# A change to a kernel

A Trainium2 kernel in raw Bass. Each change is traced through the code before it is run; then its result is given, and at the end why.

## The inputs

The reference program's inputs, by name, type and shape:

~~~text
x: float32 [8192, 128]
adj: float32 [8192, 8192]
L0_gnn_gcn_w: float32 [128, 128]
L0_gnn_gcn_b: float32 [128]
L0_gnn_ln_g: float32 [128]
L0_gnn_ln_b: float32 [128]
L0_gnn_w_in: float32 [128, 512]
L0_gnn_conv_w: float32 [256, 4]
L0_gnn_conv_b: float32 [256]
L0_gnn_w_xp: float32 [256, 40]
L0_gnn_w_dt: float32 [8, 256]
L0_gnn_b_dt: float32 [256]
L0_gnn_A_log: float32 [256, 16]
L0_gnn_D_skip: float32 [256]
L0_gnn_w_out: float32 [256, 128]
L0_ffn_W_ih: float32 [512, 128]
L0_ffn_W_hh: float32 [512, 128]
L0_ffn_b_ih: float32 [512]
L0_ffn_b_hh: float32 [512]
L0_ffn_W_lin: float32 [2, 128]
L0_ffn_b_lin: float32 [2]
L0_ffn_fw_att: float32 [1, 128]
L0_ffn_bw_att: float32 [1, 128]
~~~

## The kernel

This version passes the check below. Parts that the changes do not touch are left out, as marked.

~~~python
from contextlib import ExitStack
import numpy as np
import concourse.bass as bass
from concourse import mybir
N = 8192
D = 128
P = 128
CH = 512
NC = N // CH
BLK = N // P
PB = 4
PIECES = BLK // PB
RING = 4
XG = 16
GB = BLK // XG
DIRECT = NC - 3
DI = 256
HV = DI // P
DS = 16
TAPS = 4
HALO = TAPS - 1
DR = 8
BC = 2 * DS
XPW = 3 * BC + DR
SEG = 32
WARM = 32
NSEG = N // SEG
SPC = CH // SEG
HS = NSEG // 2
BG = 2
EPS = 1e-5
TOL = 2.0 ** -21
LN_EXP = "natural_log_exp_and_others"
PARTS = 3
WSIZE = dict(gcn=D, w_in=2 * DI, w_xp=HV * XPW, w_dt=DI, w_out=HV * D, w_ih=4 * D, w_hh=4 * D)
WOFF, _o = {}, 0
for _n, _s in WSIZE.items():
    WOFF[_n] = _o
    _o += _s
WTOT = _o
VSIZE = dict(gcn_b=1, ln_g=1, ln_b=1, conv_b=HV, conv_w=HV * TAPS, b_dt=HV, d_skip=HV, fw=1, bw=1,
             a_log=HV * DS, w_lin=2, b_lin=2, go_ih=2, go_hh=2)
VOFF, _o = {}, 0
for _n, _s in VSIZE.items():
    VOFF[_n] = _o
    _o += _s
VTOT = _o
SHARED = [("gcn", 0, "pre"), ("mean", 1, "pre"), ("var", 2, "pre"), ("out", 3, "post"),
# ... lines 49 to 51 left out
PRE_STEPS = sum(s[2] == "pre" for s in SHARED)
POST_STEPS = sum(s[2] == "post" for s in SHARED)
def shared_index(step, k, pre, post):
    if isinstance(k, int):
        before = PRE_STEPS * (min(k, NC + 1) - 1) + POST_STEPS * max(0, k - 3)
    else:
        before = (PRE_STEPS + POST_STEPS) * k - (PRE_STEPS + 3 * POST_STEPS)
    names = [s[0] for s in SHARED if (pre and s[2] == "pre") or (post and s[2] == "post")]
    return before + names.index(step)
def drains(k):
    return isinstance(k, int) and k >= NC
def planned(k, s, stage):
    late = dict(pre=8, post=3)[stage]
    if not drains(k) or s < late:
        return s
    return None if s == late else s - 1
def wait(eng, sem, value):
    if not (isinstance(value, int) and value <= 0):
        eng.wait_ge(sem, value)
def build(nc, adj_t, x_rows, x_t, weights, vectors, lstm_bias, out_t):
    F32, BF, I32 = mybir.dt.float32, mybir.dt.bfloat16, mybir.dt.int32
    ALU, ACT, AX = mybir.AluOpType, mybir.ActivationFunctionType, mybir.AxisListType
    x1_dram = nc.dram_tensor("x1_scratch", (NC, P, CH), F32, kind="Internal").ap()
    xl_dram = nc.dram_tensor("xl_scratch", (NC, P, CH), F32, kind="Internal").ap()
    ctx = ExitStack()
    with ctx:
        def sb(name, shape, dt=F32):
            return ctx.enter_context(nc.sbuf_tensor(name, shape, dt))
        def sem(name):
            return ctx.enter_context(nc.semaphore(name))
# ... lines 82 to 85 left out
        xls = ring[:, :].rearrange("p (c t) -> p c t", c=NC)
        w_sb = sb("w_sb", [P, WTOT])
        v_sb = sb("v_sb", [P, VTOT])
        sel = sb("sel", [PARTS * BC, BC * P], BF)
        mean_w = sb("mean_w", [P, P])
        ones_w = sb("ones_w", [P, P])
        eps = sb("eps", [P, 1])
        a_neg = sb("a_neg", [P, HV * DS])
        negbw = sb("negbw", [P, 1])
        go_bias = sb("go_bias", [P, 2])
        bc_parts = [sb(f"bc_parts{i}", [PARTS * BC, CH], BF) for i in range(2)]
        bc_mid = sb("bc_mid", [PARTS * BC, CH], BF)
        hstate = sb("hstate", [P, DS * HV])
        bias_in = sb("bias_in", [PARTS * BC, 2 * P])
        bias_mid = sb("bias_mid", [PARTS * BC, P], BF)
        bias_w = sb("bias_w", [PARTS * BC, P], BF)
        flag = sb("flag", [1, 1], I32)
        WORK = 29 * 1024 + 512
        work = sb("work", [P, WORK])
        at = [0]
        def carve(n):
            a = at[0]
            at[0] += n
            assert at[0] <= WORK, at[0]
            return work[:, a:a + n]
        def halves(ap):
            return ap.rearrange("p (h t) -> p h t", h=HV)
# ... lines 113 to 141 left out
        tg_c_half = tg_c.rearrange("p (k b s) -> p b k s", k=2, b=2)
        c_st = tg_c[:, NSEG:2 * NSEG]
        sg = [carve(3 * HS) for _ in range(2)]
# ... lines 145 to 149 left out
        alive = carve(1)
        passes = carve(1)
        wlin = carve(P)
        tie = carve(1)
        bw_total = carve(1)
        fin_all = ring[:, 0:N]
        bias_cols = sel[:, :].rearrange("p (n m) -> p n m", m=P)[:, 0:BG, 0:HS]
        def W(name, lo=0, hi=None):
            o = WOFF[name]
            return w_sb[:, o + lo:o + (WSIZE[name] if hi is None else hi)]
        def V(name, i=0):
            return v_sb[:, VOFF[name] + i:VOFF[name] + i + 1]
        bank = [ctx.enter_context(nc.psum_tensor(f"bank{i}", [P, CH], F32)) for i in range(8)]
        mixed, shared = bank[0], bank[2]
        da = [bank[1][:, :], bank[7][:, :]]
        da_drain = [[xh[:, (4 + HV * i + h) * CH:(5 + HV * i + h) * CH] for h in range(HV)] for i in range(2)]
        y_bank = [bank[0], bank[7]]
        ident = xh[:, CH:CH + P]
        c_sb = [xh[:, (2 + i) * CH:(3 + i) * CH] for i in range(2)]
        b_bank = [bank[3], bank[4]]
        c_bank = [bank[5], bank[6]]
        gates = [[bank[0], bank[1]], [bank[2], bank[3]]]
        count_ps = bank[4]
        l_bank = [bank[5], bank[6]]
        def sems(names):
            return [sem(n) for n in names.split()]
        consts_in, bias_loaded = sems("consts_in bias_loaded")
        consts_ready, sel_ready, init_done, bias_ready = sems("consts_ready sel_ready init_done bias_ready")
        x_in = [sem(f"x_in{i}") for i in range(XG)]
        adj_in = [sem(f"adj_in{i}") for i in range(RING)]
        xt_in = [sem(f"xt_in{i}") for i in range(2)]
        row_sum, row_mean, row_centred, row_sq = sems("row_sum row_mean row_centred row_sq")
        row_var, row_ln, row_rstd, xn_ready = sems("row_var row_ln row_rstd xn_ready")
        adj_used, mixed_copied = sems("adj_used mixed_copied")
# ... lines 184 to 190 left out
        scan_done, state_saved, hc_done, y_added = sems("scan_done state_saved hc_done y_added")
        c_copied, y_summed, ident_ready = sems("c_copied y_summed ident_ready")
        skip_ready, y_skip, y_ready = sems("skip_ready y_skip y_ready")
        x1_stored, psq_ready, prstd_ready = sems("x1_stored psq_ready prstd_ready")
        xl_ready, xl_stored, xls_in = sems("xl_ready xl_stored xls_in")
        lstm_init, guess_ready, gates_ready = sems("lstm_init guess_ready gates_ready")
        sg_ready, ig_fc_ready = sems("sg_ready ig_fc_ready")
        cell_ready, tc_ready, hid_ready = sems("cell_ready tc_ready hid_ready")
        agree_ready, agree_sum, flag_ready = sems("agree_ready agree_sum flag_ready")
        flag_seen, check_step = sems("flag_seen check_step")
        logit_ready, wsel_ready, inc_set, inc_ready = sems("logit_ready wsel_ready inc_set inc_ready")
        carry_ready, h2_ready, fwd_done, inc_bw_ready = sems("carry_ready h2_ready fwd_done inc_bw_ready")
        bwd_done, total_ready, x1_in, out_ready, out_done = sems("bwd_done total_ready x1_in out_ready out_done")
        block = ctx.enter_context(nc.Block())
        def iterations(eng, step):
            def flags(k):
                return k < NC, 1 <= k <= NC, 2 <= k <= NC + 1, 3 <= k <= NC + 2
            for k in range(4):
                step(k, k % 2, *flags(k))
            with eng.Fori(4, NC - 1, 2) as k:
                step(k, 0, True, True, True, True)
                step(k + 1, 1, True, True, True, True)
            for k in range(NC, NC + 3):
                step(k, k % 2, *flags(k))
        def by_chunk(eng, step):
            for c in range(2):
                step(c, c)
            with eng.Fori(2, NC - 1, 2) as c:
                step(c, 0)
                step(c + 1, 1)
        def make_xl(eng, ops, k):
            eng.wait_ge(prstd_ready, k - 2)
            if isinstance(k, int) and k - 3 >= DIRECT:
                dest = xls[:, k - 3, :]
                eng.wait_ge(adj_used, PIECES * NC)
            else:
                dest = xlc
                wait(eng, xl_stored, 16 * (k - 3))
            ops.tensor_tensor(out=dest.rearrange("p (t s) -> p s t", s=SPC), in0=xd.rearrange("p (s t) -> p s t", s=SPC),
                              in1=prs.rearrange("p (s t) -> p s t", s=SPC), op=ALU.mult).then_inc(xl_ready, 1)
        @block.sync
        def _(sp):
            def load_x(g):
                cols = slice(g * GB * D, (g + 1) * GB * D)
                sp.dma_start(xh[:, cols], x_rows[:, cols]).then_inc(x_in[g], 16)
            for g in range(2):
                load_x(g)
            def step(k, par, adj, pre, scan, post):
                if post:
                    wait(sp, x1_stored, 16 * (k - 4))
                    sp.dma_start(xt[1 - par], x_t[k - 3]).then_inc(xt_in[1 - par], 16)
                if adj:
                    for j in range(PIECES):
                        r = j % RING
                        wait(sp, adj_used, PIECES * k + (j - RING + 1))
                        sp.dma_start(ring[:, r * PB * CH:(r + 1) * PB * CH],
                                     adj_t[k, :, j * PB * CH:(j + 1) * PB * CH]).then_inc(adj_in[r], 16)
                        if isinstance(k, int) and k == 0:
                            if j + 2 < XG:
                                load_x(j + 2)
                            if j == PIECES - 1:
                                sp.dma_start(w_sb[:, :], weights).then_inc(consts_in, 16)
                                sp.dma_start(v_sb[:, :], vectors).then_inc(consts_in, 16)
            iterations(sp, step)
            sp.wait_ge(adj_used, PIECES * NC)
            sp.wait_ge(xl_stored, 16 * DIRECT)
            sp.dma_start(xls[:, 0:DIRECT, :], xl_dram[0:DIRECT].rearrange("c p t -> p c t")).then_inc(xls_in, 16)
            sp.wait_ge(x1_stored, 16 * NC)
            sp.wait_ge(xl_ready, NC)
            sp.dma_start(x1_all.rearrange("p (c t) -> p c t", c=NC), x1_dram.rearrange("c p t -> p c t")).then_inc(x1_in, 16)
            for i in range(NC):
                sp.wait_ge(out_ready, i + 1)
                sp.dma_start(out_t[i], fin_all[:, i * CH:(i + 1) * CH]).then_inc(out_done, 16)
            sp.wait_ge(out_done, 16 * NC)
        @block.tensor
        def _(pe):
            def step(k, par, adj, pre, scan, post):
                if isinstance(k, int) and k == 1:
                    pe.wait_ge(consts_in, 32)
                    pe.wait_ge(consts_ready, 1)
                    pe.wait_ge(sel_ready, 4)
                cs = k - 2
                def shared_step(name):
                    i = shared_index(name, k, pre, post)
                    wait(pe, shared_read, i)
                    out = shared[:, :]
                    if name == "gcn":
                        pe.wait_ge(mixed_copied, k)
                        ins = [(W("gcn"), m1)]
                    elif name == "mean":
# ... lines 281 to 304 left out
                    for n, (a, b) in enumerate(ins):
                        last = nc.tensor.matmul(out, a, b, start=(n == 0), stop=(n == len(ins) - 1))
                    last.then_inc(shared_written, 1)
                def spread(bank_, used, ready, row, n):
                    if used is not None:
                        wait(pe, used, DS * cs + (n - 1))
                    nc.tensor.matmul(bank_[n % 2][:, :], sel[:, row * P:(row + 1) * P],
                                     bc_parts[par][:, :], start=True, stop=True).then_inc(ready, 1)
                def spread_c(n):
                    if drains(k) and (cs > NC - 2 or n >= 2):
                        pe.wait_ge(c_copied, DS * (cs - (NC - 2)) + (n - 1))
                        spread(c_bank, None, c_ready, DS + n, n)
                    else:
                        spread(c_bank, hc_done, c_ready, DS + n, n)
                def mid_slot(s):
                    shared_steps(s, 0.5)
                    if scan and s > 0:
                        spread_c(s)
                def state_sum(n, c):
                    if n == 0:
                        pe.wait_ge(mixed_copied, NC)
                        pe.wait_ge(ident_ready, 2)
                        pe.wait_ge(y_skip, k - 2)
                    pe.wait_ge(hc_done, DS * c + n + 1)
                    for h in range(HV):
                        last = nc.tensor.matmul(y_bank[h][:, :], ident, hc[n % 2][:, h, :], start=(n == 0),
                                                stop=(n == DS - 1))
                    last.then_inc(y_summed, 1)
                def shared_steps(s, part):
                    for name, slot, stage in SHARED:
                        now = planned(k, s, stage)
                        if now is not None and slot == now + part and (pre if stage == "pre" else post):
                            shared_step(name)
                for s in range(16):
# ... lines 339 to 347 left out
                    if adj:
# ... lines 349 to 355 left out
                        for b in range(PB):
# ... lines 357 to 360 left out
                            last = nc.tensor.matmul(mixed[:, :], xn[:, j, :], a, start=(j == 0), stop=(j == BLK - 1))
                        last.then_inc(adj_used, 1)
                    else:
                        mid_slot(s)
                        if s < 2 and drains(k - 1):
                            state_sum(DS - 2 + s, cs - 1)
                        if scan and s >= 2:
                            state_sum(s - 2, cs)
            iterations(pe, step)
            pe.wait_ge(bias_ready, 1)
            pe.wait_ge(lstm_init, 2)
            pe.wait_ge(xls_in, 16)
            pass_no = pe.alloc_register("pe_pass")
            go_on = pe.alloc_register("pe_go")
            pe.reg_mov(pass_no, 0)
            pe.reg_mov(go_on, 1)
            def input_part(t, tau_par, b, alone=False):
                g = gates[b][tau_par]
                nc.tensor.matmul(g[:, 0:BG * HS], bias_w[:, :], bias_cols, start=True, stop=False, skip_group_check=True)
                for q in range(4):
                    last = nc.tensor.matmul(g[:, q * HS:(q + 1) * HS], W("w_ih", q * D, (q + 1) * D),
                                     xls[:, b * (NC // 2):(b + 1) * (NC // 2), bass.ds(t * SPC, SPC)],
                                     start=False, stop=alone and q == 3, skip_group_check=True)
                if alone:
                    last.then_inc(gates_ready, 1)
            def hidden_part(t, tau_par, b, done):
                g = gates[b][tau_par]
                wait(pe, hid_ready, done)
                for q in range(4):
                    last = nc.tensor.matmul(g[:, q * HS:(q + 1) * HS], W("w_hh", q * D, (q + 1) * D),
                                            hs[:, t, b * HS:(b + 1) * HS],
                                            start=False, stop=(q == 3), skip_group_check=True)
                last.then_inc(gates_ready, 1)
            def two_steps(t, done, first, last_pair, from_zero=False):
                for e in range(2):
                    for b in range(2):
                        if not (from_zero and e == 0):
                            hidden_part(t + e, e, b, 0 if first and e == 0 else done + 2 * (t + e) + (b - 1))
                        if not (last_pair and e == 1):
                            input_part(t + e + 1, 1 - e, b)
            def run_steps(begin, done, from_zero=False):
                for b in range(2):
                    if from_zero and b == 1:
                        pe.wait_ge(xl_ready, NC)
                    input_part(begin, 0, b, from_zero)
                two_steps(begin, done, True, False, from_zero)
                with pe.Fori(begin + 2, SEG - 3, 2) as t:
                    two_steps(t, done, False, False)
                two_steps(SEG - 2, done, False, True)
            run_steps(SEG - WARM, -2 * (SEG - WARM), from_zero=True)
            pe.wait_ge(guess_ready, 1)
            with pe.While(lambda: pe.snap(go_on)):
                pn = pe.snap(pass_no)
                run_steps(0, 2 * SEG * pn + 2 * WARM)
                pe.wait_ge(agree_ready, pn + 1)
                nc.tensor.matmul(count_ps[:, 0:1], ones_w[:, :], agree, start=True, stop=True).then_inc(agree_sum, 1)
                pe.wait_ge(flag_ready, pn + 1)
                pe.sem_inc(flag_seen, 1)
# ... lines 419 to 421 left out
            def chunk(i, q):
                wait(pe, wsel_ready, i - 1)
                nc.tensor.matmul(l_bank[q][:, :], wlin, hs[:, 1:SEG + 1, bass.ds(i * SPC, SPC)],
                                 start=True, stop=True).then_inc(logit_ready, 1)
            by_chunk(pe, chunk)
        @block.scalar
        def _(act):
            act.dma_start(bias_in[0:4, :], lstm_bias).then_inc(bias_loaded, 16)
            act.dma_start(bias_in[32:36, :], lstm_bias).then_inc(bias_loaded, 16)
            act.dma_start(bias_in[64:68, :], lstm_bias).then_inc(bias_loaded, 16)
            act.preload_act_table_set(LN_EXP)
            act.wait_ge(consts_ready, 1)
            for g in range(XG):
                blk = slice(GB * g, GB * g + GB)
                act.wait_ge(row_centred, g + 1)
                if g:
# ... lines 438 to 440 left out
                nc.scalar.activation(stat[:, 2, blk], stat[:, 1, blk], ACT.Ln,
                                     bias=eps[:, :], scale=1.0 / D).then_inc(row_ln, 1)
                act.wait_ge(row_ln, g + 1)
                nc.scalar.activation(stat[:, 3, blk], stat[:, 2, blk], ACT.Exp,
                                     scale=-0.5).then_inc(row_rstd, 1)
            act.wait_ge(consts_in, 32)
            o = VOFF["a_log"]
            nc.scalar.activation(a_neg[:, :], v_sb[:, o:o + HV * DS], ACT.Exp).then_inc(init_done, 1)
            def step(k, par, adj, pre, scan, post):
                cs, q = k - 2, 1 - par
                def written(name):
                    act.wait_ge(shared_written, shared_index(name, k, pre, post) + 1)
# ... lines 453 to 510 left out
                def post_part(s):
# ... lines 512 to 521 left out
                    if s == 7:
                        written("pvar")
                        nc.scalar.activation(prs, shared[:, :], ACT.Ln, bias=eps[:, :]).then_inc(shared_read, 1)
                        act.wait_ge(shared_read, shared_index("pvar", k, pre, post) + 1)
                        nc.scalar.activation(prs, prs, ACT.Exp, scale=-0.5).then_inc(prstd_ready, 1)
                    if s == 12:
                        if not (isinstance(k, int) and k - 3 >= DIRECT):
                            act.wait_ge(xl_ready, k - 2)
                            act.dma_start(xl_dram[k - 3], xlc).then_inc(xl_stored, 16)
                def copy_c(n):
                    act.wait_ge(c_ready, DS * cs + n + 1)
                    act.wait_ge(adj_used, PIECES * NC)
                    act.wait_ge(hc_done, DS * cs + (n - 1))
                    nc.scalar.activation(c_sb[n % 2], c_bank[n % 2][:, :], ACT.Copy).then_inc(c_copied, 1)
                for s in range(16):
                    if scan and drains(k) and s >= 1:
                        copy_c(s - 1)
                    if pre and s == 0:
                        act.wait_ge(adj_used, PIECES * k)
                        nc.scalar.activation(m1, mixed[:, :], ACT.Copy).then_inc(mixed_copied, 1)
                    if scan:
                        if s == 0:
                            act.wait_ge(dt_ready, cs + 1)
                        for h in range(HV):
                            if drains(k):
                                act.wait_ge(scan_done, HV * DS * cs + (HV * (s - 2) + h + 1))
                            else:
# ... lines 549 to 554 left out
                        post_part(planned(k, s, "post"))
                if scan and drains(k):
                    copy_c(DS - 1)
            iterations(act, step)
            act.preload_act_table_set("sigmoid_and_others")
            act.wait_ge(lstm_init, 2)
            act.wait_ge(bias_ready, 2)
            pass_no = act.alloc_register("act_pass")
            go_on = act.alloc_register("act_go")
            act.reg_mov(pass_no, 0)
            act.reg_mov(go_on, 1)
            def run_steps(begin, base):
                with act.Fori(begin, SEG - 1, 2) as t:
                    for e in range(2):
                        for b in range(2):
                            done = base + 2 * t + (2 * e + b + 1)
                            g = gates[b][e]
                            act.wait_ge(gates_ready, done)
                            nc.scalar.activation(tg_c_half[:, b, 0, :], g[:, 2 * HS:3 * HS], ACT.Tanh, bias=go_bias[:, 0:1])
                            nc.scalar.activation(sg[b][:, 0:2 * HS], g[:, 0:2 * HS], ACT.Sigmoid).then_inc(sg_ready, 1)
                            nc.scalar.activation(sg[b][:, 2 * HS:3 * HS], g[:, 3 * HS:4 * HS], ACT.Sigmoid,
                                                 bias=go_bias[:, 1:2])
                            act.wait_ge(cell_ready, done)
                            nc.scalar.activation(tc[b], c_st[:, b * HS:(b + 1) * HS], ACT.Tanh).then_inc(tc_ready, 1)
            run_steps(SEG - WARM, -2 * (SEG - WARM))
            with act.While(lambda: act.snap(go_on)):
                pn = act.snap(pass_no)
                run_steps(0, 2 * SEG * pn + 2 * WARM)
# ... lines 583 to 586 left out
            def scaled_sum(i, q):
                act.wait_ge(inc_ready, i + 1)
                wait(act, bwd_done, i - 1)
                nc.scalar.activation(inc_bw[q], inc[q][:, 1:CH + 1], ACT.Copy, scale=negbw[:, :]).then_inc(inc_bw_ready, 1)
            def chunk(i, q):
                wait(act, fwd_done, i - 1)
                nc.scalar.activation(h2[q].rearrange("p (s t) -> p t s", s=SPC),
                                     hs[:, 1:SEG + 1, bass.ds(i * SPC, SPC)], ACT.Copy, scale=2.0).then_inc(h2_ready, 1)
                if not (isinstance(i, int) and i == 0):
                    scaled_sum(i - 1, 1 - q)
# ... lines 597 to 600 left out
        def _(pool):
            nc.gpsimd.memset(sel[:, :], 0.0).then_inc(sel_ready, 1)
            view = sel[:, :].rearrange("p (n m) -> p n m", m=P)
            for g in range(PARTS):
                pool.wait_ge(sel_ready, g + 1)
                nc.gpsimd.affine_select(out=view, in_=view, compare_op=ALU.not_equal, fill=1.0, base=-BC * g,
                                        pattern=[[-1, BC], [0, P]], channel_multiplier=1).then_inc(sel_ready, 1)
            pool.wait_ge(consts_in, 32)
            def step(k, par, adj, pre, scan, post):
                cs, q = k - 2, 1 - par
                def pre_part(s):
                    if drains(k):
                        return
                    if s == 12:
                        pool.wait_ge(log_dt, k)
                        pool.wait_ge(rem_dt, k)
                        nc.gpsimd.tensor_tensor(out=wb, in0=wd, in1=wb, op=ALU.subtract).then_inc(sum_dt, 1)
                    if s == 13:
                        pool.wait_ge(sum_dt, k)
                        pool.wait_ge(pos_dt, HV * k)
                        nc.gpsimd.tensor_tensor(out=dt[q], in0=wa, in1=wb, op=ALU.add).then_inc(dt_ready, 1)
                    if s == 14:
                        pool.wait_ge(dt_ready, k)
                        nc.gpsimd.tensor_tensor(out=dtu[q], in0=dt[q], in1=u[q], op=ALU.mult).then_inc(dtu_ready, 1)
                def post_part(s):
                    if s == 0 and not drains(k):
                        pool.wait_ge(y_added, (DS - 1) * (k - 2))
                        pool.wait_ge(skip_ready, k - 2)
                        nc.gpsimd.tensor_tensor(out=yv, in0=yv, in1=acc, op=ALU.add).then_inc(y_skip, 1)
                        pool.wait_ge(y_skip, k - 2)
                        pool.wait_ge(sz_ready, k - 2)
                        nc.gpsimd.tensor_tensor(out=yv, in0=yv, in1=sz[q], op=ALU.mult).then_inc(y_ready, 1)
                    if s == 8 and not (isinstance(k, int) and k == NC + 2):
                        make_xl(pool, nc.gpsimd, k)
                def add(n):
                    pool.wait_ge(hc_done, DS * cs + n + 1)
                    if n > 1:
                        pool.wait_ge(y_added, (DS - 1) * cs + (n - 1))
                    nc.gpsimd.tensor_tensor(out=acc, in0=hc[0] if n == 1 else acc, in1=hc[n % 2],
                                            op=ALU.add).then_inc(y_added, 1)
                def make_hc(n):
                    pool.wait_ge(c_copied, DS * (cs - (NC - 2)) + n + 1)
                    pool.wait_ge(scan_done, HV * DS * cs + HV * (n + 1))
                    if n < 2:
                        pool.wait_ge(y_added, (DS - 1) * (NC - 2))
                    wait(pool, y_summed, DS * (cs - (NC - 2)) + (n - 1))
                    nc.gpsimd.tensor_tensor(out=hc[n % 2], in0=hb[n % 2],
                                            in1=c_sb[n % 2].unsqueeze(1).broadcast_to([P, HV, CH]),
                                            op=ALU.mult).then_inc(hc_done, 1)
                if drains(k) and k == NC:
                    pool.wait_ge(adj_used, PIECES * NC)
                    nc.gpsimd.memset(ident, 0.0).then_inc(ident_ready, 1)
                    pool.wait_ge(ident_ready, 1)
                    nc.gpsimd.affine_select(out=ident, in_=ident, compare_op=ALU.not_equal, fill=1.0, base=0,
                                            pattern=[[-1, P]], channel_multiplier=1).then_inc(ident_ready, 1)
                for s in range(16):
                    if post and s == 0:
                        post_part(s)
                    if scan and drains(k):
                        make_hc(s)
                    elif scan and s >= 2:
                        add(s - 1)
                    if pre:
                        pre_part(s)
                    if post and s > 0:
                        post_part(planned(k, s, "post"))
                if scan and not drains(k):
                    add(DS - 1)
            iterations(pool, step)
            def chunk(i, q):
                o = fin_all[:, bass.ds(i * CH, CH)]
                pool.wait_ge(fwd_done, i + 1)
                pool.wait_ge(inc_bw_ready, i + 1)
                nc.gpsimd.tensor_tensor(out=o, in0=inc_bw[q], in1=o, op=ALU.add).then_inc(bwd_done, 1)
            by_chunk(pool, chunk)
        @block.vector
        def _(dve):
# ... lines 678 to 682 left out
            def blocks(g):
                return slice(GB * g, GB * g + GB)
            def spread(k, g):
                return stat[:, k, blocks(g)].unsqueeze(2).broadcast_to([P, GB, D])
            def centre(g):
                dve.wait_ge(x_in[g], 16)
                nc.vector.reduce_sum(stat[:, 0, blocks(g)], xn[:, blocks(g), :], axis=AX.X).then_inc(row_sum, 1)
                dve.wait_ge(row_sum, g + 1)
                nc.vector.tensor_scalar(stat[:, 0, blocks(g)], stat[:, 0, blocks(g)], 1.0 / D, None, ALU.mult).then_inc(row_mean, 1)
                dve.wait_ge(row_mean, g + 1)
                nc.vector.tensor_tensor(out=xn[:, blocks(g), :], in0=xn[:, blocks(g), :], in1=spread(0, g),
                                        op=ALU.subtract).then_inc(row_centred, 1)
            centre(0)
            for g in range(XG):
                dve.wait_ge(row_sq, g + 1)
                nc.vector.reduce_sum(stat[:, 1, blocks(g)], sq_rows, axis=AX.X).then_inc(row_var, 1)
                if 0 < g < XG - 1:
                    centre(g + 1)
                dve.wait_ge(row_rstd, g + 1)
                nc.vector.tensor_tensor(out=xn[:, blocks(g), :], in0=xn[:, blocks(g), :], in1=spread(3, g),
                                        op=ALU.mult).then_inc(xn_ready, 1)
                if g == 0:
                    centre(1)
            dve.wait_ge(init_done, 1)
            nc.vector.tensor_scalar(a_neg[:, :], a_neg[:, :], -1.0, None, ALU.mult).then_inc(init_done, 1)
            nc.vector.tensor_scalar(negbw[:, :], V("bw"), -1.0, None, ALU.mult)
            nc.vector.memset(bias_w[:, :], 0.0).then_inc(bias_ready, 1)
            dve.wait_ge(bias_loaded, 48)
            n = [0]
            def link(ins):
                n[0] += 1
                ins.then_inc(check_step, 1)
                dve.wait_ge(check_step, n[0])
            for i in range(2):
                nc.vector.tensor_tensor(out=go_bias[:, i:i + 1], in0=V("go_ih", i), in1=V("go_hh", i), op=ALU.add)
            full, tail = bias_in[:, 0:P], bias_in[:, P:2 * P]
            for i in range(PARTS):
                r = slice(32 * i, 32 * i + 4)
                link(nc.vector.tensor_tensor(out=full[r], in0=full[r], in1=tail[r], op=ALU.add))
                link(nc.vector.tensor_copy(bias_mid[r, :], full[r]))
                for _ in range(i):
                    link(nc.vector.tensor_tensor(out=full[r], in0=full[r], in1=bias_mid[r, :], op=ALU.subtract))
                    link(nc.vector.tensor_copy(bias_mid[r, :], full[r]))
                if i == 0:
                    dve.wait_ge(bias_ready, 1)
                link(nc.vector.tensor_copy(bias_w[r, :], bias_mid[r, :]))
            dve.sem_inc(bias_ready, 1)
            def step(k, par, adj, pre, scan, post):
                cs, q = k - 2, 1 - par
                def written(name):
                    dve.wait_ge(shared_written, shared_index(name, k, pre, post) + 1)
                def side_part(slot):
                    s, t = planned(k, slot, "pre"), planned(k, slot, "post")
# ... lines 736 to 740 left out
                    if pre and s == 1:
                        written("mean")
                        nc.vector.tensor_tensor(out=ht, in0=ht, in1=shared[:, :], op=ALU.subtract).then_inc(shared_read, 1)
                    if post and t == 3:
                        written("out")
# ... lines 746 to 804 left out
                def both(ap):
                    return ap[:, :].unsqueeze(1).broadcast_to([P, HV, CH])
                def make_dbu(n):
                    dve.wait_ge(b_ready, DS * cs + n + 1)
                    wait(dve, scan_done, HV * (DS * cs + n - 1) if isinstance(cs, int) else HV * DS * cs + HV * (n - 1))
                    nc.vector.tensor_tensor(out=dbu[n % 2], in0=dtu[par], in1=both(b_bank[n % 2]),
                                            op=ALU.mult).then_inc(dbu_done, 1)
                def make_hc(n):
                    dve.wait_ge(c_ready, DS * cs + n + 1)
                    dve.wait_ge(scan_done, HV * DS * cs + HV * (n + 1))
                    wait(dve, y_added, (DS - 1) * cs + (max(n - 2, 1) if n >= 2 else n - 1))
                    nc.vector.tensor_tensor(out=hc[n % 2], in0=hb[n % 2], in1=both(c_bank[n % 2]),
                                            op=ALU.mult).then_inc(hc_done, 1)
                    save_state(n)
                def save_state(n):
                    nc.vector.tensor_copy(hstate[:, HV * n:HV * n + HV], hb[n % 2][:, :, CH - 1]).then_inc(state_saved, 1)
                def after_scan(n):
                    if drains(k):
                        dve.wait_ge(scan_done, HV * DS * cs + HV * (n + 1))
                        save_state(n)
                    else:
                        make_hc(n)
# ... lines 827 to 834 left out
                    nc.vector.tensor_tensor(out=tie, in0=V("b_lin", 0), in1=V("b_lin", 1), op=ALU.subtract)
                    nc.vector.memset(c_st, 0.0).then_inc(lstm_init, 1)
                    dve.wait_ge(lstm_init, 1)
                    nc.vector.tensor_tensor(out=wlin, in0=V("w_lin", 1).broadcast_to([P, P]),
                                            in1=V("w_lin", 0).broadcast_to([P, P]), op=ALU.subtract).then_inc(lstm_init, 1)
# ... lines 840 to 871 left out
            def run_steps(begin, base):
                with dve.Fori(begin, SEG) as t:
                    for b in range(2):
                        seg = slice(b * HS, (b + 1) * HS)
                        done = base + 2 * t + (b + 1)
                        dve.wait_ge(sg_ready, done)
                        nc.vector.tensor_tensor(out=ig_fc[b].rearrange("p (k s) -> p k s", k=2),
                                                in0=sg[b][:, 0:2 * HS].rearrange("p (k s) -> p k s", k=2),
                                                in1=tg_c_half[:, b], op=ALU.mult).then_inc(ig_fc_ready, 1)
                        dve.wait_ge(ig_fc_ready, done)
                        nc.vector.tensor_tensor(out=c_st[:, seg], in0=ig_fc[b][:, 0:HS], in1=ig_fc[b][:, HS:2 * HS],
                                                op=ALU.add).then_inc(cell_ready, 1)
                        dve.wait_ge(tc_ready, done)
                        nc.vector.tensor_tensor(out=hs[:, t + 1, seg], in0=sg[b][:, 2 * HS:3 * HS], in1=tc[b],
                                                op=ALU.mult).then_inc(hid_ready, 1)
# ... lines 887 to 893 left out
            with dve.While(lambda: dve.snap(go_on)):
# ... lines 895 to 898 left out
                def then(ins):
                    k[0] += 1
                    ins.then_inc(check_step, 1)
                    dve.wait_ge(check_step, base + k[0])
                dve.wait_ge(hid_ready, 2 * SEG * pn + 2 * (WARM + SEG))
                E = NSEG - 1
# ... lines 905 to 946 left out
            def add_forward(i, q):
                dve.wait_ge(h2_ready, i + 1)
                dve.wait_ge(carry_ready, i + 1)
                dve.wait_ge(inc_ready, i + 1)
                nc.vector.scalar_tensor_tensor(out=fin_all[:, bass.ds(i * CH, CH)], in0=inc[q][:, 0:CH], scalar=V("fw"),
                                               in1=h2[q], op0=ALU.mult, op1=ALU.add).then_inc(fwd_done, 1)
# ... lines 953 to 958 left out
            for i in range(NC):
                o = fin_all[:, i * CH:(i + 1) * CH]
                dve.wait_ge(bwd_done, i + 1)
                nc.vector.scalar_tensor_tensor(out=o, in0=o, scalar=bw_total, in1=x1_all[:, i * CH:(i + 1) * CH],
                                               op0=ALU.add, op1=ALU.add).then_inc(out_ready, 1)
_INS = ["adj_t", "x_rows", "x_t", "weights", "vectors", "lstm_bias"]
def kernel(**inputs):
    import concourse.bacc as bacc
    from concourse.bass_utils import run_bass_kernel_spmd
    a = {k: np.asarray(v) for k, v in inputs.items()}
    g, f = "L0_gnn_", "L0_ffn_"
    x, adj = a["x"], a["adj"]
    def gate_rows(b):
        return b.reshape(4, D)
    def by_half(v):
        v = v.reshape(HV, P, -1)
        return np.concatenate([v[h] for h in range(HV)], axis=1)
    w_xp = a[g + "w_xp"]
    w_xp = np.concatenate([w_xp[:, DR:]] * PARTS + [w_xp[:, :DR]], axis=1)
    w_dt = np.zeros((P, DI), np.float32)
    w_dt[PARTS * BC:XPW] = a[g + "w_dt"]
    weights = np.concatenate([a[g + "gcn_w"], a[g + "w_in"], by_half(w_xp), w_dt, by_half(a[g + "w_out"]),
                              a[f + "W_ih"].T, a[f + "W_hh"].T], axis=1)
    def col(v):
        return v.reshape(P, 1)
    vectors = np.concatenate([col(a[g + "gcn_b"]), col(a[g + "ln_g"]), col(a[g + "ln_b"]), by_half(a[g + "conv_b"]),
                              by_half(a[g + "conv_w"]), by_half(a[g + "b_dt"]), by_half(a[g + "D_skip"]),
                              col(a[f + "fw_att"]), col(a[f + "bw_att"]), by_half(a[g + "A_log"]),
                              a[f + "W_lin"].T, np.broadcast_to(a[f + "b_lin"], (P, 2)),
                              gate_rows(a[f + "b_ih"])[2:].T, gate_rows(a[f + "b_hh"])[2:].T], axis=1)
    arrays = dict(
        adj_t=adj.reshape(NC, CH, P, BLK).transpose(0, 2, 3, 1).reshape(NC, P, BLK * CH),
        x_rows=x.reshape(P, BLK * D),
        x_t=x.reshape(NC, CH, D).transpose(0, 2, 1),
        weights=weights, vectors=vectors,
        lstm_bias=np.concatenate([gate_rows(a[f + "b_ih"]), gate_rows(a[f + "b_hh"])], axis=1),
    )
    arrays = {k: np.ascontiguousarray(v) for k, v in arrays.items()}
    nc = bacc.Bacc("TRN2", target_bir_lowering=False, num_devices=1)
    args = [nc.dram_tensor(n, arrays[n].shape, mybir.dt.from_np(arrays[n].dtype), kind="ExternalInput").ap() for n in _INS]
    out = nc.dram_tensor("out_t", (NC, P, CH), mybir.dt.float32, kind="ExternalOutput").ap()
    build(nc, *args, out)
# ... lines 1001 to 1003 left out
~~~

## The check

Each version is built for the chip and then run in the instruction-level simulator with its race detector on. The run must end, and the outputs must be finite and agree with the reference within bounds. A version can fail by a data race, a semaphore race, a deadlock, NaN or inf, wrong values, a read of memory that it has not written, or a refusal by the build. The simulator fills memory that was never written with NaN and refuses most reads of bytes that still belong to an earlier tile.

## Change 1, to the kernel above

~~~diff
--- before.py
+++ after.py
@@ -39,7 +39,7 @@
     _o += _s
 WTOT = _o
 VSIZE = dict(gcn_b=1, ln_g=1, ln_b=1, conv_b=HV, conv_w=HV * TAPS, b_dt=HV, d_skip=HV, fw=1, bw=1,
-             a_log=HV * DS, w_lin=2, b_lin=2, go_ih=2, go_hh=2)
+             a_log=HV * DS, w_lin=2, b_lin=2)
 VOFF, _o = {}, 0
 for _n, _s in VSIZE.items():
     VOFF[_n] = _o
@@ -92,15 +92,14 @@
         eps = sb("eps", [P, 1])
         a_neg = sb("a_neg", [P, HV * DS])
         negbw = sb("negbw", [P, 1])
-        go_bias = sb("go_bias", [P, 2])
         bc_parts = [sb(f"bc_parts{i}", [PARTS * BC, CH], BF) for i in range(2)]
         bc_mid = sb("bc_mid", [PARTS * BC, CH], BF)
         hstate = sb("hstate", [P, DS * HV])
-        bias_in = sb("bias_in", [PARTS * BC, 2 * P])
-        bias_mid = sb("bias_mid", [PARTS * BC, P], BF)
-        bias_w = sb("bias_w", [PARTS * BC, P], BF)
+        bias_rows = sb("bias_rows", [2, 4 * D])
+        first_row = sb("first_row", [2, P])
+        less_first = sb("less_first", [P, P])
         flag = sb("flag", [1, 1], I32)
-        WORK = 29 * 1024 + 512
+        WORK = 29 * 1024
         work = sb("work", [P, WORK])
         at = [0]
         def carve(n):
@@ -153,7 +152,6 @@
         tie = carve(1)
         bw_total = carve(1)
         fin_all = ring[:, 0:N]
-        bias_cols = sel[:, :].rearrange("p (n m) -> p n m", m=P)[:, 0:BG, 0:HS]
         def W(name, lo=0, hi=None):
             o = WOFF[name]
             return w_sb[:, o + lo:o + (WSIZE[name] if hi is None else hi)]
@@ -168,13 +166,15 @@
         c_sb = [xh[:, (2 + i) * CH:(3 + i) * CH] for i in range(2)]
         b_bank = [bank[3], bank[4]]
         c_bank = [bank[5], bank[6]]
-        gates = [[bank[0], bank[1]], [bank[2], bank[3]]]
+        cell_gates = [[bank[0], bank[1]], [bank[2], bank[3]]]
+        out_gate = [[bank[4], bank[7]], [bank[5], bank[6]]]
         count_ps = bank[4]
         l_bank = [bank[5], bank[6]]
         def sems(names):
             return [sem(n) for n in names.split()]
         consts_in, bias_loaded = sems("consts_in bias_loaded")
-        consts_ready, sel_ready, init_done, bias_ready = sems("consts_ready sel_ready init_done bias_ready")
+        consts_ready, sel_ready, init_done, fold_ready = sems("consts_ready sel_ready init_done fold_ready")
+        folded, w_ih_ready, xl_one = sems("folded w_ih_ready xl_one")
         x_in = [sem(f"x_in{i}") for i in range(XG)]
         adj_in = [sem(f"adj_in{i}") for i in range(RING)]
         xt_in = [sem(f"xt_in{i}") for i in range(2)]
@@ -194,7 +194,7 @@
         x1_stored, psq_ready, prstd_ready = sems("x1_stored psq_ready prstd_ready")
         xl_ready, xl_stored, xls_in = sems("xl_ready xl_stored xls_in")
         lstm_init, guess_ready, gates_ready = sems("lstm_init guess_ready gates_ready")
-        sg_ready, ig_fc_ready = sems("sg_ready ig_fc_ready")
+        out_gate_ready, sg_ready, ig_fc_ready = sems("out_gate_ready sg_ready ig_fc_ready")
         cell_ready, tc_ready, hid_ready = sems("cell_ready tc_ready hid_ready")
         agree_ready, agree_sum, flag_ready = sems("agree_ready agree_sum flag_ready")
         flag_seen, check_step = sems("flag_seen check_step")
@@ -228,6 +228,9 @@
                 wait(eng, xl_stored, 16 * (k - 3))
             ops.tensor_tensor(out=dest.rearrange("p (t s) -> p s t", s=SPC), in0=xd.rearrange("p (s t) -> p s t", s=SPC),
                               in1=prs.rearrange("p (s t) -> p s t", s=SPC), op=ALU.mult).then_inc(xl_ready, 1)
+            if isinstance(k, int) and k - 3 >= DIRECT:
+                eng.wait_ge(xl_ready, k - 2)
+                ops.memset(xls[0:1, k - 3, :], 1.0).then_inc(xl_one, 1)
         @block.sync
         def _(sp):
             def load_x(g):
@@ -264,7 +267,15 @@
             sp.wait_ge(out_done, 16 * NC)
         @block.tensor
         def _(pe):
+            def fold_bias():
+                pe.wait_ge(mixed_copied, NC)
+                pe.wait_ge(fold_ready, 6)
+                pe.wait_ge(bias_loaded, 16)
+                nc.tensor.matmul(mixed[:, :], less_first[:, :], W("w_ih"), start=True, stop=False)
+                nc.tensor.matmul(mixed[:, :], first_row[:, :], bias_rows[:, :], start=False, stop=True).then_inc(folded, 1)
             def step(k, par, adj, pre, scan, post):
+                if isinstance(k, int) and k == NC:
+                    fold_bias()
                 if isinstance(k, int) and k == 1:
                     pe.wait_ge(consts_in, 32)
                     pe.wait_ge(consts_ready, 1)
@@ -322,7 +333,7 @@
                         spread_c(s)
                 def state_sum(n, c):
                     if n == 0:
-                        pe.wait_ge(mixed_copied, NC)
+                        pe.wait_ge(w_ih_ready, 1)
                         pe.wait_ge(ident_ready, 2)
                         pe.wait_ge(y_skip, k - 2)
                     pe.wait_ge(hc_done, DS * c + n + 1)
@@ -367,30 +378,36 @@
                         if scan and s >= 2:
                             state_sum(s - 2, cs)
             iterations(pe, step)
-            pe.wait_ge(bias_ready, 1)
             pe.wait_ge(lstm_init, 2)
+            pe.wait_ge(w_ih_ready, 1)
             pe.wait_ge(xls_in, 16)
+            pe.wait_ge(xl_one, 1)
             pass_no = pe.alloc_register("pe_pass")
             go_on = pe.alloc_register("pe_go")
             pe.reg_mov(pass_no, 0)
             pe.reg_mov(go_on, 1)
+            def gate_out(tau_par, b, q):
+                if q == 3:
+                    return out_gate[b][tau_par][:, 0:HS]
+                return cell_gates[b][tau_par][:, q * HS:(q + 1) * HS]
             def input_part(t, tau_par, b, alone=False):
-                g = gates[b][tau_par]
-                nc.tensor.matmul(g[:, 0:BG * HS], bias_w[:, :], bias_cols, start=True, stop=False, skip_group_check=True)
                 for q in range(4):
-                    last = nc.tensor.matmul(g[:, q * HS:(q + 1) * HS], W("w_ih", q * D, (q + 1) * D),
-                                     xls[:, b * (NC // 2):(b + 1) * (NC // 2), bass.ds(t * SPC, SPC)],
-                                     start=False, stop=alone and q == 3, skip_group_check=True)
+                    last = nc.tensor.matmul(gate_out(tau_par, b, q), W("w_ih", q * D, (q + 1) * D),
+                                            xls[:, b * (NC // 2):(b + 1) * (NC // 2), bass.ds(t * SPC, SPC)],
+                                            start=(q in (0, 3)), stop=alone and q in (2, 3), skip_group_check=True)
+                    if alone and q == 2:
+                        last.then_inc(gates_ready, 1)
                 if alone:
-                    last.then_inc(gates_ready, 1)
+                    last.then_inc(out_gate_ready, 1)
             def hidden_part(t, tau_par, b, done):
-                g = gates[b][tau_par]
                 wait(pe, hid_ready, done)
                 for q in range(4):
-                    last = nc.tensor.matmul(g[:, q * HS:(q + 1) * HS], W("w_hh", q * D, (q + 1) * D),
+                    last = nc.tensor.matmul(gate_out(tau_par, b, q), W("w_hh", q * D, (q + 1) * D),
                                             hs[:, t, b * HS:(b + 1) * HS],
-                                            start=False, stop=(q == 3), skip_group_check=True)
-                last.then_inc(gates_ready, 1)
+                                            start=False, stop=(q in (2, 3)), skip_group_check=True)
+                    if q == 2:
+                        last.then_inc(gates_ready, 1)
+                last.then_inc(out_gate_ready, 1)
             def two_steps(t, done, first, last_pair, from_zero=False):
                 for e in range(2):
                     for b in range(2):
@@ -401,7 +418,7 @@
             def run_steps(begin, done, from_zero=False):
                 for b in range(2):
                     if from_zero and b == 1:
-                        pe.wait_ge(xl_ready, NC)
+                        pe.wait_ge(xl_one, 1 + NC - DIRECT)
                     input_part(begin, 0, b, from_zero)
                 two_steps(begin, done, True, False, from_zero)
                 with pe.Fori(begin + 2, SEG - 3, 2) as t:
@@ -426,9 +443,7 @@
             by_chunk(pe, chunk)
         @block.scalar
         def _(act):
-            act.dma_start(bias_in[0:4, :], lstm_bias).then_inc(bias_loaded, 16)
-            act.dma_start(bias_in[32:36, :], lstm_bias).then_inc(bias_loaded, 16)
-            act.dma_start(bias_in[64:68, :], lstm_bias).then_inc(bias_loaded, 16)
+            act.dma_start(bias_rows[:, :], lstm_bias).then_inc(bias_loaded, 16)
             act.preload_act_table_set(LN_EXP)
             act.wait_ge(consts_ready, 1)
             for g in range(XG):
@@ -539,6 +554,9 @@
                     if pre and s == 0:
                         act.wait_ge(adj_used, PIECES * k)
                         nc.scalar.activation(m1, mixed[:, :], ACT.Copy).then_inc(mixed_copied, 1)
+                    if isinstance(k, int) and k == NC and s == 0:
+                        act.wait_ge(folded, 1)
+                        nc.scalar.activation(W("w_ih"), mixed[:, :], ACT.Copy).then_inc(w_ih_ready, 1)
                     if scan:
                         if s == 0:
                             act.wait_ge(dt_ready, cs + 1)
@@ -558,7 +576,6 @@
             iterations(act, step)
             act.preload_act_table_set("sigmoid_and_others")
             act.wait_ge(lstm_init, 2)
-            act.wait_ge(bias_ready, 2)
             pass_no = act.alloc_register("act_pass")
             go_on = act.alloc_register("act_go")
             act.reg_mov(pass_no, 0)
@@ -568,12 +585,12 @@
                     for e in range(2):
                         for b in range(2):
                             done = base + 2 * t + (2 * e + b + 1)
-                            g = gates[b][e]
+                            g = cell_gates[b][e]
                             act.wait_ge(gates_ready, done)
-                            nc.scalar.activation(tg_c_half[:, b, 0, :], g[:, 2 * HS:3 * HS], ACT.Tanh, bias=go_bias[:, 0:1])
+                            nc.scalar.activation(tg_c_half[:, b, 0, :], g[:, 2 * HS:3 * HS], ACT.Tanh)
                             nc.scalar.activation(sg[b][:, 0:2 * HS], g[:, 0:2 * HS], ACT.Sigmoid).then_inc(sg_ready, 1)
-                            nc.scalar.activation(sg[b][:, 2 * HS:3 * HS], g[:, 3 * HS:4 * HS], ACT.Sigmoid,
-                                                 bias=go_bias[:, 1:2])
+                            act.wait_ge(out_gate_ready, done)
+                            nc.scalar.activation(sg[b][:, 2 * HS:3 * HS], out_gate[b][e][:, 0:HS], ACT.Sigmoid)
                             act.wait_ge(cell_ready, done)
                             nc.scalar.activation(tc[b], c_st[:, b * HS:(b + 1) * HS], ACT.Tanh).then_inc(tc_ready, 1)
             run_steps(SEG - WARM, -2 * (SEG - WARM))
@@ -605,6 +622,16 @@
                 pool.wait_ge(sel_ready, g + 1)
                 nc.gpsimd.affine_select(out=view, in_=view, compare_op=ALU.not_equal, fill=1.0, base=-BC * g,
                                         pattern=[[-1, BC], [0, P]], channel_multiplier=1).then_inc(sel_ready, 1)
+            nc.gpsimd.memset(first_row[:, :], 0.0).then_inc(fold_ready, 1)
+            nc.gpsimd.memset(less_first[:, :], 0.0).then_inc(fold_ready, 1)
+            pool.wait_ge(fold_ready, 2)
+            nc.gpsimd.memset(first_row[:, 0:1], 1.0).then_inc(fold_ready, 1)
+            nc.gpsimd.affine_select(out=less_first[:, :], in_=less_first[:, :], compare_op=ALU.not_equal, fill=1.0, base=0,
+                                    pattern=[[-1, P]], channel_multiplier=1).then_inc(fold_ready, 1)
+            pool.wait_ge(fold_ready, 4)
+            nc.gpsimd.memset(less_first[0:1, :], -1.0).then_inc(fold_ready, 1)
+            pool.wait_ge(fold_ready, 5)
+            nc.gpsimd.memset(less_first[:, 0:1], 0.0).then_inc(fold_ready, 1)
             pool.wait_ge(consts_in, 32)
             def step(k, par, adj, pre, scan, post):
                 cs, q = k - 2, 1 - par
@@ -647,6 +674,9 @@
                     nc.gpsimd.tensor_tensor(out=hc[n % 2], in0=hb[n % 2],
                                             in1=c_sb[n % 2].unsqueeze(1).broadcast_to([P, HV, CH]),
                                             op=ALU.mult).then_inc(hc_done, 1)
+                if isinstance(k, int) and k == NC + 1:
+                    pool.wait_ge(xls_in, 16)
+                    nc.gpsimd.memset(xls[0:1, 0:DIRECT, :], 1.0).then_inc(xl_one, 1)
                 if drains(k) and k == NC:
                     pool.wait_ge(adj_used, PIECES * NC)
                     nc.gpsimd.memset(ident, 0.0).then_inc(ident_ready, 1)
@@ -706,27 +736,11 @@
             dve.wait_ge(init_done, 1)
             nc.vector.tensor_scalar(a_neg[:, :], a_neg[:, :], -1.0, None, ALU.mult).then_inc(init_done, 1)
             nc.vector.tensor_scalar(negbw[:, :], V("bw"), -1.0, None, ALU.mult)
-            nc.vector.memset(bias_w[:, :], 0.0).then_inc(bias_ready, 1)
-            dve.wait_ge(bias_loaded, 48)
             n = [0]
             def link(ins):
                 n[0] += 1
                 ins.then_inc(check_step, 1)
                 dve.wait_ge(check_step, n[0])
-            for i in range(2):
-                nc.vector.tensor_tensor(out=go_bias[:, i:i + 1], in0=V("go_ih", i), in1=V("go_hh", i), op=ALU.add)
-            full, tail = bias_in[:, 0:P], bias_in[:, P:2 * P]
-            for i in range(PARTS):
-                r = slice(32 * i, 32 * i + 4)
-                link(nc.vector.tensor_tensor(out=full[r], in0=full[r], in1=tail[r], op=ALU.add))
-                link(nc.vector.tensor_copy(bias_mid[r, :], full[r]))
-                for _ in range(i):
-                    link(nc.vector.tensor_tensor(out=full[r], in0=full[r], in1=bias_mid[r, :], op=ALU.subtract))
-                    link(nc.vector.tensor_copy(bias_mid[r, :], full[r]))
-                if i == 0:
-                    dve.wait_ge(bias_ready, 1)
-                link(nc.vector.tensor_copy(bias_w[r, :], bias_mid[r, :]))
-            dve.sem_inc(bias_ready, 1)
             def step(k, par, adj, pre, scan, post):
                 cs, q = k - 2, 1 - par
                 def written(name):
@@ -968,8 +982,6 @@
     a = {k: np.asarray(v) for k, v in inputs.items()}
     g, f = "L0_gnn_", "L0_ffn_"
     x, adj = a["x"], a["adj"]
-    def gate_rows(b):
-        return b.reshape(4, D)
     def by_half(v):
         v = v.reshape(HV, P, -1)
         return np.concatenate([v[h] for h in range(HV)], axis=1)
@@ -984,14 +996,13 @@
     vectors = np.concatenate([col(a[g + "gcn_b"]), col(a[g + "ln_g"]), col(a[g + "ln_b"]), by_half(a[g + "conv_b"]),
                               by_half(a[g + "conv_w"]), by_half(a[g + "b_dt"]), by_half(a[g + "D_skip"]),
                               col(a[f + "fw_att"]), col(a[f + "bw_att"]), by_half(a[g + "A_log"]),
-                              a[f + "W_lin"].T, np.broadcast_to(a[f + "b_lin"], (P, 2)),
-                              gate_rows(a[f + "b_ih"])[2:].T, gate_rows(a[f + "b_hh"])[2:].T], axis=1)
+                              a[f + "W_lin"].T, np.broadcast_to(a[f + "b_lin"], (P, 2))], axis=1)
     arrays = dict(
         adj_t=adj.reshape(NC, CH, P, BLK).transpose(0, 2, 3, 1).reshape(NC, P, BLK * CH),
         x_rows=x.reshape(P, BLK * D),
         x_t=x.reshape(NC, CH, D).transpose(0, 2, 1),
         weights=weights, vectors=vectors,
-        lstm_bias=np.concatenate([gate_rows(a[f + "b_ih"]), gate_rows(a[f + "b_hh"])], axis=1),
+        lstm_bias=np.stack([a[f + "b_ih"], a[f + "b_hh"]]),
     )
     arrays = {k: np.ascontiguousarray(v) for k, v in arrays.items()}
     nc = bacc.Bacc("TRN2", target_bir_lowering=False, num_devices=1)
~~~

### Trace

**Step 1. The hunks.**
- `VSIZE` drops `go_ih`, `go_hh`; the host `vectors` drops the same four columns.
- SBUF: `go_bias`, `bias_in`, `bias_mid`, `bias_w` and the view `bias_cols` go. `bias_rows` [2,512], `first_row` [2,128], `less_first` [128,128] come, all fp32. `WORK` shrinks by 512.
- PSUM: `cell_gates` keeps banks 0–3; `out_gate` takes banks 4, 7 (b=0) and 5, 6 (b=1).
- Semaphores: `bias_ready` goes; `fold_ready`, `folded`, `w_ih_ready`, `xl_one`, `out_gate_ready` come.
- `make_xl`: memset of `xls[0:1, k-3, :]` for direct chunks.
- PE: `fold_bias` into `mixed` (bank 0) at k=16; `state_sum` waits on `w_ih_ready`; new LSTM waits, start/stop flags and increments.
- ACT: one bias DMA; a copy of `mixed` onto `W("w_ih")`; activations without bias; a wait on `out_gate_ready`.
- Pool: builds `first_row`, `less_first`; memset of `xls[0:1, 0:DIRECT, :]` at k=17.
- DVE: the bias block goes. Host: `lstm_bias` is [2,512].

**Step 2. Does `WORK` still hold every carve?** The diff removes no `carve`. Lines 113 to 149 are partly left out, so the total cannot be formed; `assert at[0] <= WORK` would refuse the build if the carves exceeded 29696. SBUF falls by 2048+8+1024+256+256 = 3592 bytes per partition and rises by 2048+512+512 = 3072. The net use is lower.

**Step 3. Pool's constants.** Counts of `fold_ready`: two zero memsets reach 2, behind which come the column memset and the `affine_select` (different tensors, 3 and 4). `wait_ge(fold_ready, 4)` precedes the row memset (5), and `wait_ge(fold_ready, 5)` precedes the column memset (6). Each overlapping write has a wait on the full count. PE waits for 6. `bias_loaded` now has one DMA, and PE waits for 16.

**Step 4. The fold's arithmetic.** `less_first` L has L[p,p]=1 for p≥1, L[0,m]=−1 for m≥1, column 0 zero. `L.T @ W` gives row m = W[m]−W[0] and row 0 = 0. `first_row.T @ bias_rows` adds b_ih+b_hh on row 0 and zeros elsewhere. With x[0] replaced by 1 the product is b + Σ(W[m]−W[0])x[m], which equals Wx+b when the features sum to zero. `xl = xd*prs`, where `prs` is per token; `xd` is written in left-out lines. Both matmuls cover 128×512 of bank 0, `start=True` first.

**Step 5. Bank 0 at k=16.** `fold_bias` opens step 16 on PE and waits `mixed_copied >= 16`. ACT makes that increment at k=16, s=0, after `adj_used >= 256`, which PE completed in step 15. ACT then waits `folded`, copies, and increments `w_ih_ready`. `state_sum` at n=0 (k=16, s=2) waits `w_ih_ready >= 1` before it writes `y_bank[0]`. The copy overwrites `W("w_ih")` only after `folded`, and the Trainium skill (PSUM — Partial Sum Buffer) states that matmuls complete in program order, so the first matmul's read is over. No cycle: `copy_c` starts at s=1, after these lines.

**Step 6. Who writes `xl_one`?** DIRECT = 13. Pool's `post_part` at planned slot 8 runs `make_xl` for k=16 (chunk 13) and k=17 (chunk 14). With `late = 3`, planned 8 is s=9. k=18 is excluded on Pool (`k == NC + 2`); the DVE caller is among the left-out lines. The order on Pool:
- k=16, s=9: memset of chunk 13, `xl_one` = 1.
- k=17, top: `wait_ge(xls_in, 16)`, memset of chunks 0–12, `xl_one` = 2.
- k=17, s=9: memset of chunk 14, `xl_one` = 3.
- k=18: chunk 15 makes 4, which matches `1 + NC - DIRECT` = 4.

**Step 7. Can `xls_in` arrive by k=17?** SP finishes its iterations first. Its step 18 waits `x1_stored >= 16*14`, the store of chunk 13, made in post k=16. It then waits `xl_stored >= 208` (chunk 12, k=15) and issues the load. Pool's k=17 work feeds only chunk 14 and later. The printed lines give no cycle; the x1 store is left out.

**Step 8. Does `pe.wait_ge(xl_one, 1)` cover the b=0 read?** The first `input_part(0, 0, 0, True)` reads `xls[:, 0:8, 0:16]`, partition 0 included. Its row of ones is written by the k=17 memset, the second increment. The wait is met by the first increment, chunk 13's, so this line orders nothing about chunks 0–7. Another chain must be sought.

**Step 9. A chain through `hc_done`.** At k=17, cs=15, `scan` holds (2 ≤ 17 ≤ 17). On Pool the memset stands before `make_hc(0)`, whose instruction increments `hc_done` to 241. On PE, `state_sum(0, 15)` at k=17, s=2 waits `hc_done >= 16*15+0+1` = 241, and step 18 waits for 255 and 256. All this precedes the LSTM. So PE observes Pool instructions issued after the memset. Does that imply the memset is complete? The Trainium skill (GPSIMD Engine Reference) states per-core progress: each core starts instruction N+1 once it finishes its share of N, and an instruction completes when all eight cores are done. Core 0 owns partition 0, so it finishes the memset before its share of `make_hc(0)`. The page's warning concerns a later Pool read without a semaphore wait; here PE waits on a later completion. The access is ordered.

**Step 10. Is the wait a semaphore race?** The increments 1, 2, 3 come from Pool in one program order, so value 1 is always met by the chunk-13 memset. Increment 4 follows `prstd_ready >= 16`; ACT reaches it after `copy_c(15)` of k=17, which waits `hc_done >= 254`, after increment 3 (k=17, s=9). The order is fixed. The wait for 4 needs all four and covers the b=1 read of chunks 8–15.

**Step 11. The direct memsets.** `wait_ge(xl_ready, k - 2)` is 14 at k=16: chunks 0–13 give 14, so the write to the same bytes is complete. SP's `x1_all` load waits `xl_ready >= 16` and targets another name.

**Step 12. LSTM banks and flags.** `start` at q=0 clears the cell bank's bits, q=1 and q=2 overwrite columns 128–383, q=3 starts its own bank; `hidden_part` accumulates. Each of `gates_ready` and `out_gate_ready` increments once per step and b. Reuse: `input_part(t+e+1, 1-e, b)` follows `hidden_part`, which waits `hid_ready` for the previous step of b; that follows DVE's wait on `tc_ready`, issued on ACT after all three gate reads. ACT reads the cell bank after q=2, while q=3 writes another bank.

**Step 13. Banks 4–7 on entry, and `count_ps`.** Bank 4 was last read by `make_dbu`, upstream of `hc_done` 256. Banks 5 and 6 were read by `copy_c`, also upstream. Bank 7 is first rewritten by `input_part(1, 1, 0)`, where e=0 skips `hidden_part`; its last reader, like bank 0's, is `finish_y` for chunk 15, left out, with `lstm_init >= 2` set in left-out context. `count_ps` is written after `agree_ready`, which follows all `hid_ready`; the next pass rewrites bank 4 after `flag_ready`. `l_bank` follows the same wait.

**Step 14. Removed waits.** `bias_ready` on PE and ACT guarded `bias_w` and `go_bias` only. `link` and `n` remain, with `n` now starting at 0 for later users.

**Step 15. Weighing.** No printed line gives a certain fault. The riskiest new access is PE's read of partition 0 of `xls[:, 0:8]`: `xl_one >= 1` does not guard it, and `pe.wait_ge(hc_done, DS * c + n + 1)` does. Should the detector not credit Pool's in-order completion, a data race would be reported. Bank 7, `WORK` and the zero-sum tolerance remain smaller risks. The version is expected to pass.

Verdict before the run: it passes the check (chance of passing: 62 in 100).

### Result

The version passed the check. It also gave the right result on a Trainium2 chip.

## Why change 1 passed

A near version failed with a data race:

~~~text
PsumBankConflict: PSUM bank conflict (core 0): Activation READ(bank0) and the earlier PE WRITE(bank0) both use PSUM bank 0, partitions 0-31, and nothing orders them: the earlier instruction is PE instruction #1846 and engine Activation is only synchronized with PE instructions through #1845.
Prior Instruction I-1915 :  PE Matmult out=[dt.float32@bank0_set+384:[[512, 128], [1, 128]]] in=[dt.float32@ring_set:[[8192, 128], [512, 8], [1, 16]], dt.float32@w_sb_set+1744:[[2384, 128], [1, 128]]] start_tensor_calc=False stop_tensor_calc=True tile_size=(128, 128) tile_position=(0, 0)  update:S[out_gate_ready]++1
[cut]
~~~

From that version to this one:

~~~diff
--- before.py
+++ after.py
@@ -167,5 +167,6 @@
         b_bank = [bank[3], bank[4]]
         c_bank = [bank[5], bank[6]]
-        gates = [[bank[0], bank[1]], [bank[2], bank[3]]]
+        cell_gates = [[bank[0], bank[1]], [bank[2], bank[3]]]
+        out_gate = [[bank[4], bank[7]], [bank[5], bank[6]]]
         count_ps = bank[4]
         l_bank = [bank[5], bank[6]]
@@ -386,10 +387,13 @@
             pe.reg_mov(pass_no, 0)
             pe.reg_mov(go_on, 1)
+            def gate_out(tau_par, b, q):
+                if q == 3:
+                    return out_gate[b][tau_par][:, 0:HS]
+                return cell_gates[b][tau_par][:, q * HS:(q + 1) * HS]
             def input_part(t, tau_par, b, alone=False):
-                g = gates[b][tau_par]
                 for q in range(4):
-                    last = nc.tensor.matmul(g[:, q * HS:(q + 1) * HS], W("w_ih", q * D, (q + 1) * D),
-                                     xls[:, b * (NC // 2):(b + 1) * (NC // 2), bass.ds(t * SPC, SPC)],
-                                     start=(q == 0), stop=alone and q == 3, skip_group_check=True)
+                    last = nc.tensor.matmul(gate_out(tau_par, b, q), W("w_ih", q * D, (q + 1) * D),
+                                            xls[:, b * (NC // 2):(b + 1) * (NC // 2), bass.ds(t * SPC, SPC)],
+                                            start=(q in (0, 3)), stop=alone and q in (2, 3), skip_group_check=True)
                     if alone and q == 2:
                         last.then_inc(gates_ready, 1)
@@ -397,10 +401,9 @@
                     last.then_inc(out_gate_ready, 1)
             def hidden_part(t, tau_par, b, done):
-                g = gates[b][tau_par]
                 wait(pe, hid_ready, done)
                 for q in range(4):
-                    last = nc.tensor.matmul(g[:, q * HS:(q + 1) * HS], W("w_hh", q * D, (q + 1) * D),
+                    last = nc.tensor.matmul(gate_out(tau_par, b, q), W("w_hh", q * D, (q + 1) * D),
                                             hs[:, t, b * HS:(b + 1) * HS],
-                                            start=False, stop=(q == 3), skip_group_check=True)
+                                            start=False, stop=(q in (2, 3)), skip_group_check=True)
                     if q == 2:
                         last.then_inc(gates_ready, 1)
@@ -583,10 +586,10 @@
                         for b in range(2):
                             done = base + 2 * t + (2 * e + b + 1)
-                            g = gates[b][e]
+                            g = cell_gates[b][e]
                             act.wait_ge(gates_ready, done)
                             nc.scalar.activation(tg_c_half[:, b, 0, :], g[:, 2 * HS:3 * HS], ACT.Tanh)
                             nc.scalar.activation(sg[b][:, 0:2 * HS], g[:, 0:2 * HS], ACT.Sigmoid).then_inc(sg_ready, 1)
                             act.wait_ge(out_gate_ready, done)
-                            nc.scalar.activation(sg[b][:, 2 * HS:3 * HS], g[:, 3 * HS:4 * HS], ACT.Sigmoid)
+                            nc.scalar.activation(sg[b][:, 2 * HS:3 * HS], out_gate[b][e][:, 0:HS], ACT.Sigmoid)
                             act.wait_ge(cell_ready, done)
                             nc.scalar.activation(tc[b], c_st[:, b * HS:(b + 1) * HS], ACT.Tanh).then_inc(tc_ready, 1)
~~~

The most fragile place is the split LSTM gate signal. The change moves `gates_ready` to the `q == 2` matmul, so ScalarE starts reading the cell gates while TensorE can still be writing the `q == 3` gate.

The rule comes from the Trainium skill (PSUM — Partial Sum Buffer), and the message agrees: two engines on one bank and quadrant collide even at disjoint columns. `if q == 3: return out_gate[b][tau_par][:, 0:HS]` keeps the change right. The fourth gate goes to bank 4, 7, 5 or 6, read only after `act.wait_ge(out_gate_ready, done)`, and `start=(q in (0, 3))` opens a group in that bank.

The near version kept all four gates in `gates[b][tau_par]`. Its prior instruction writes `bank0_set+384`, which is `3 * HS`, with weights at `w_sb_set+1744`: the `w_ih` offset 1360 plus 384. It updates `out_gate_ready`, so it is the `q == 3` matmul of the first `input_part`. ScalarE was synchronized only through #1845, likely the `q == 2` matmul, and read bank 0 unordered against #1846; the read is likely the Tanh. On a chip the page describes a collision error and wrong reads (not run).

The kernel before the change also held four gates in one bank; there `gates_ready` came from the last matmul.

The trace in hindsight. Step 12 decided it: "ACT reads the cell bank after q=2, while q=3 writes another bank."

Step 2 is false in one sum: "falls by … 3592 bytes" omits the four `v_sb` columns, 16 bytes; the fall is 3608. The conclusion stands.

Step 13 named `finish_y` as last reader of banks 0 and 7, a guess on left-out lines. Steps 4, 6, 7 and 14 also rested partly on left-out lines.

The pass settles the `WORK` assert and the tolerance of the fold. The detector reported nothing on bank 7 or on the `xls[:, 0:8]` read, which step 9 ordered through `hc_done`; the chip run gave the right result.

To carry over. When a ready increment moves to an earlier matmul of a group, check which PSUM bank and quadrant each later matmul writes: where nothing orders that matmul against the released engine's read, it must not write a bank and quadrant that the released engine reads, since disjoint columns of one bank and quadrant still collide.
